# A change to a kernel

A Trainium2 kernel in raw Bass. Each change is traced through the code before it is run; then its result is given, and at the end why.

## The inputs

From the reference program:

~~~python
kernel_name = 'mk_adj_preln_d2_adj_128_95fbd6'
_drawn_inputs = setup_inputs
def setup_inputs(seed: int = 0):
    np.random.seed(seed)
    _w = jnp.asarray
    def _rec_inputs():
        import jax
        import jax.numpy as jnp
        _gk = jax.random.key(seed)
        x = -0.000929 + 1 * jax.random.normal(jax.random.fold_in(_gk, 1), (8192, 128), jnp.float32)
        _a = jax.random.bernoulli(jax.random.fold_in(_gk, 2), 0.00195312, (8192, 8192))
        _a = jnp.logical_or(_a, jnp.swapaxes(_a, -1, -2))
        _a = jnp.logical_or(_a, jnp.eye(8192, dtype=bool))
        adj = _a.astype(jnp.int32)
        return x, adj
    x, adj = _rec_inputs()
    def _L0_gnn_setup():
        import jax
        import jax.numpy as jnp
        import numpy as np
        from jax import lax
        N = 8192
        F = 128
        CHUNK = 64
        key = jax.random.key(seed)
        kx, ka = jax.random.split(key)
        X = jax.random.normal(kx, (N, F), dtype=jnp.float32)
        adj = jax.random.randint(ka, (N, N), 0, 2, dtype=jnp.int32)
        return {'X': X, 'adj': adj}
    _L0_gnn_all = _L0_gnn_setup()
    _L0_gnn_in = {k: v for k, v in _L0_gnn_all.items() if k in ()}
    del _L0_gnn_all
    def _L1_gnn_setup():
        import jax, jax.numpy as jnp
        import numpy as np
        NEG_INF = -9000000000000000.0
        ALPHA = 0.2
        key = jax.random.key(seed)
        k1, k2, k3, k4 = jax.random.split(key, 4)
        N, F_IN, H, D = (8192, 128, 4, 32)
        h = jax.random.normal(k1, (N, F_IN), dtype=jnp.float32)
        adj = jax.random.randint(k2, (N, N), 0, 2, dtype=jnp.int32)
        W = jax.random.normal(k3, (F_IN, H * D), dtype=jnp.float32) * (1.0 / np.sqrt(F_IN))
        a = jax.random.normal(k4, (1, H, 2 * D), dtype=jnp.float32)
        return {'h': h, 'adj': adj, 'W': W, 'a': a}
    _L1_gnn_all = _L1_gnn_setup()
    _L1_gnn_in = {k: v for k, v in _L1_gnn_all.items() if k in ('W', 'a', )}
    del _L1_gnn_all
    return {
        "x": x,
        "adj": adj,
        "L1_gnn_W": _L1_gnn_in["W"],
        "L1_gnn_a": _L1_gnn_in["a"],
    }
def setup_inputs(seed=0):
    import zlib
    import numpy as np
    out = dict(_drawn_inputs(seed))
    spreads = {}
    factors = {}
    for name, (base, spread) in spreads.items():
        noise = np.random.default_rng([zlib.crc32(name.encode()), seed]).standard_normal(out[name].shape)
        drawn = base * np.exp(spread * noise) if base else spread * noise
        out[name] = jnp.asarray(drawn.astype(out[name].dtype))
    for name, factor in factors.items():
        out[name] = (out[name] * factor).astype(out[name].dtype)
    return out
~~~

## The kernel

This version passes the check below. Parts that the changes do not touch are left out, as marked.

~~~python
from contextlib import ExitStack
import concourse.bass as bass
import concourse.mybir as mybir
NODES = 8192
FEAT = 128
HEADS = 4
HDIM = FEAT // HEADS
ROWS = 128
TILES = NODES // ROWS
CHUNK = 128
CHUNKS = NODES // CHUNK
SLOTS = 64
ROUNDS = SLOTS // 8
GROW = FEAT + HEADS
WINDOW = 8
PLACES = WINDOW * ROWS
LEAD = WINDOW + 2
COUNT, NODE, NODE1 = SLOTS, SLOTS + 1, SLOTS + 2
RECORD = SLOTS + 3
LEVELS = [*range(26, 46), 48, 52, 56, 60, 64]
DIGIT = 128
BLOCK = SLOTS
BLOCKS = NODES // BLOCK
EPS = 1e-5
SLOPE = 0.2
MASKED = 9.0e15
PAD_SCORE = -1.0e17
ALL = 16
def gnn_program(nc, x, adj, weight, attn, out):
    f32, bf16, i32, u32 = mybir.dt.float32, mybir.dt.bfloat16, mybir.dt.int32, mybir.dt.uint32
    ALU, ACT, AX = mybir.AluOpType, mybir.ActivationFunctionType, mybir.AxisListType
    node_table = nc.dram_tensor("node_table", (NODES + 1, FEAT), f32).ap()
    attn_table = nc.dram_tensor("attn_table", (NODES + 1, GROW), f32).ap()
    mid = nc.dram_tensor("mid", (NODES, FEAT), f32).ap()
    ctx = ExitStack()
    with ctx:
        def sb(name, shape, dt=f32):
            return ctx.enter_context(nc.sbuf_tensor(name, shape, dt))
        def ps(name, shape):
            return ctx.enter_context(nc.psum_tensor(name, shape, f32))
        def sem(name):
            return ctx.enter_context(nc.semaphore(name))
        adj_in = [sb(f"adj_in{b}", [ROWS, NODES], i32) for b in range(2)]
        keys = sb("keys", [ROWS, NODES], bf16)
        gath = [sb(f"gath{b}", [ROWS, SLOTS, GROW]) for b in range(2)]
# ... lines 46 to 64 left out
        x_t = [sb(f"x_t{b}", [ROWS, FEAT]) for b in range(2)]
        mid_t = [sb(f"mid_t{b}", [ROWS, FEAT]) for b in range(2)]
        row_t = [sb(f"row_t{b}", [ROWS, GROW]) for b in range(2)]
        src_score = sb("src_score", [ROWS, TILES, HEADS])
        nb_max = sb("nb_max", [ROWS, FEAT])
        bn = sb("bn", [ROWS, 6])
        mean_var = sb("mean_var", [ROWS, 2])
        std = sb("std", [ROWS, 1])
        rstd = sb("rstd", [ROWS, 1])
        shift = sb("shift", [ROWS, 1])
        normed = sb("normed", [ROWS, FEAT])
        normed_T = sb("normed_T", [FEAT, ROWS])
        stat = sb("stat", [ROWS, TILES])
        stat_r = sb("stat_r", [ROWS, TILES])
        eps_t = sb("eps_t", [ROWS, 1])
        quarter = sb("quarter", [ROWS, 1])
        ones = sb("ones", [ROWS, ROWS])
        ident = sb("ident", [ROWS, ROWS])
        w_cat = sb("w_cat", [FEAT, FEAT + 2 * HEADS])
        w_T = sb("w_T", [FEAT, FEAT])
        a_blocks = sb("a_blocks", [FEAT, 2 * HEADS])
        pad_row = sb("pad_row", [1, GROW])
        score = sb("score", [ROWS, HEADS, SLOTS])
        prob = sb("prob", [ROWS, HEADS, SLOTS])
        peak = sb("peak", [ROWS, HEADS])
        total = sb("total", [ROWS, HEADS])
        agg = sb("agg", [ROWS, FEAT])
        neg = sb("neg", [ROWS, FEAT])
        neg_exp = sb("neg_exp", [ROWS, FEAT])
        pos = sb("pos", [ROWS, FEAT])
        out_t = [sb(f"out_t{b}", [ROWS, FEAT]) for b in range(2)]
        bad = sb("bad", [ROWS, TILES])
        empty = sb("empty", [ROWS, TILES])
        bad_row = sb("bad_row", [ROWS, 1])
        bad_count = sb("bad_count", [1, 1], i32)
        peak_new = sb("peak_new", [ROWS, HEADS])
        rescale = sb("rescale", [ROWS, HEADS])
        part = sb("part", [ROWS, FEAT])
        part_sum = sb("part_sum", [ROWS, HEADS])
        p_keys = ps("p_keys", [ROWS, PLACES])
        p_sorted = ps("p_sorted", [ROWS, WINDOW, ROWS])
        p_T = ps("p_T", [FEAT, ROWS])
        p_row = ps("p_row", [ROWS, FEAT + 2 * HEADS])
        p_w = ps("p_w", [FEAT, FEAT])
        p_small = ps("p_small", [FEAT, 2 * HEADS + 1])
        p_a = p_small[:, 0:2 * HEADS]
        p_bad = p_small[0:1, 2 * HEADS:]
        weights_loaded = sem("weights_loaded")
        a_zeroed = sem("a_zeroed")
        a_loaded = sem("a_loaded")
        all_x_loaded = sem("all_x_loaded")
        const_made = sem("const_made")
        pad_made = sem("pad_made")
        setup = sem("setup")
        var_made = sem("var_made")
        std_made = sem("std_made")
        nodes_normed = sem("nodes_normed")
        nodes_relued = sem("nodes_relued")
        nodes_stored = sem("nodes_stored")
        wT_done = sem("wT_done")
        wT_copied = sem("wT_copied")
        wa_done = sem("wa_done")
        w_ready = sem("w_ready")
        adj_loaded = [sem(f"adj_loaded{b}") for b in range(2)]
        cast_done = sem("cast_done")
        squares_done = sem("squares_done")
        keys_used = sem("keys_used")
        build_step = sem("build_step")
        diag_made = sem("diag_made")
# ... lines 134 to 182 left out
        adj_rows = adj.rearrange("(t p) n -> t p n", p=ROWS)
# ... lines 184 to 189 left out
        all_x = gath[0][:, 0:TILES, 0:FEAT]
        all_sq = gath[1][:, 0:TILES, 0:FEAT]
        class Tile:
            def __init__(self, v, j):
                self.v, self.j = v, j
                self.number = WINDOW * v + j
                self.half = (WINDOW // 2) * v + j // 2
                self.b, self.s, self.k = j % 2, j % 4, j % WINDOW
                self.window = v + j // WINDOW
            def plus(self, d):
                return Tile(self.v, self.j + d)
        def tile_of(rows, t):
            return rows[bass.ds(t, 1), :, :].rearrange("o p f -> (o p) f")
        def column(tensor, t):
            return tensor[:, bass.ds(t, 1), :].rearrange("p o c -> p (o c)")
        def stepper(engine, semaphore):
            count = [0]
            engine.sem_clear(semaphore)
            def step(ins):
                count[0] += 1
                ins.then_inc(semaphore, 1)
                engine.wait_ge(semaphore, count[0])
            return step
        def steps(engine, body):
            for j in range(LEAD):
                body(Tile(0, j), None)
            turns = (TILES - 2 * WINDOW) // WINDOW
            with engine.Fori(0, turns) as v:
                for j in range(WINDOW):
                    body(Tile(v, j + LEAD), Tile(v, j))
            for j in range(turns * WINDOW, TILES):
                body(Tile(0, j + LEAD) if j + LEAD < TILES else None, Tile(0, j))
        def sorted_tiles(engine, body, per_turn=WINDOW):
            with engine.Fori(0, TILES // WINDOW - 1) as v:
                for j in range(WINDOW):
                    body(Tile(v, j))
            for j in range(TILES - WINDOW, TILES):
                body(Tile(0, j))
        def level_of(slot):
            return max([level for level in LEVELS if level <= slot], default=0)
        def by_level(engine, length, levels, body):
            if len(levels) == 1:
                body(levels[0])
                return
            mid_level = len(levels) // 2
            with engine.If(length <= levels[mid_level - 1]):
                by_level(engine, length, levels[:mid_level], body)
            with engine.Else():
                by_level(engine, length, levels[mid_level:], body)
        def longest(engine, s):
            return engine.value_load(stage[s][0:1, COUNT:COUNT + 1], min_val=0, max_val=SLOTS)
        @block.sync
        def _(sp):
            sp.sem_inc(squares_done, 2)
            sp.dma_start(all_x, x.rearrange("(t p) f -> p t f", p=ROWS)).then_inc(all_x_loaded, ALL)
            sp.dma_start(w_cat[:, 0:FEAT], weight).then_inc(weights_loaded, ALL)
            sp.wait_ge(a_zeroed, 1)
            for h in range(HEADS):
                for col, lo in ((h, HDIM), (HEADS + h, 0)):
                    sp.dma_start(a_blocks[h * HDIM:(h + 1) * HDIM, col:col + 1],
                                 attn[0, h, lo:lo + HDIM].unsqueeze(1)).then_inc(a_loaded, ALL)
            def load_adj(n):
                sp.wait_ge(squares_done, n.number + 1)
                sp.dma_start(adj_in[n.b][:], tile_of(adj_rows, n.number)).then_inc(adj_loaded[n.b], ALL)
            for j in range(2):
                load_adj(Tile(0, j))
            sp.wait_ge(nodes_relued, 1)
            sp.dma_start(node_table[1:NODES + 1, :].rearrange("(t p) f -> p t f", p=ROWS), all_x).then_inc(nodes_stored, ALL)
            def turn(n, q):
                if n is not None and not (isinstance(n.v, int) and n.number + 2 >= TILES):
                    load_adj(n.plus(2))
                if q is not None:
                    sp.wait_ge(mid_made, q.number + 1)
                    sp.dma_start(tile_of(mid_rows, q.number), mid_t[q.b][:]).then_inc(mid_stored[q.b], ALL)
            steps(sp, turn)
            for b in range(2):
                sp.wait_ge(mid_stored[b], ALL * (1 + TILES // 2))
            sp.wait_ge(verdict, 1)
            bad_rows = sp.value_load(bad_count[0:1, 0:1], min_val=0, max_val=ROWS)
            with sp.If(bad_rows == 0):
                sp.sem_inc(out_made, 2)
                def load_mid(q):
                    sp.wait_ge(out_made, q.number + 1)
                    sp.dma_start(mid_t[q.b][:], tile_of(mid_rows, q.number)).then_inc(mid_loaded[q.b], ALL)
                sorted_tiles(sp, load_mid)
            with sp.Else():
                def dense_blocks(t_all, rows_of, width):
                    with sp.Fori(0, BLOCKS // 2) as c2:
                        for b in range(2):
                            n = t_all * BLOCKS + 2 * c2 + b
                            sp.wait_ge(dense_free, n + 1)
                            src = rows_of[bass.ds(2 * c2 + b, 1), :, :].rearrange("o k f -> (o k) f")
                            sp.dma_start(gath[b][:, :, 0:width], src.unsqueeze(0).to_broadcast([ROWS, BLOCK, width])).then_inc(dense_loaded[b], ALL)
                for b in range(2):
                    sp.wait_ge(scattered[b], ALL * (1 + TILES // 2))
                with sp.Fori(0, TILES) as t:
                    sp.wait_ge(dense_mask_free, t + 1)
                    sp.dma_start(adj_in[0][:], tile_of(adj_rows, t)).then_inc(dense_adj_loaded, ALL)
                    sp.dma_start(x_t[0][:], tile_of(x_rows, t)).then_inc(dense_x_loaded, ALL)
                    dense_blocks(t, node_blocks, FEAT)
                    sp.wait_ge(mid_made, t + TILES + 1)
                    sp.dma_start(tile_of(mid_rows, t), mid_t[0][:]).then_inc(mid_stored[0], ALL)
                    sp.wait_ge(row_made, t + TILES + 1)
                    sp.dma_start(tile_of(attn_rows, t), row_t[0][:]).then_inc(dense_row_stored, ALL)
                sp.wait_ge(mid_stored[0], ALL * (1 + TILES // 2 + TILES))
                sp.wait_ge(dense_row_stored, ALL * (1 + TILES))
                with sp.Fori(0, TILES) as t:
                    sp.wait_ge(dense_mask_free, t + TILES + 1)
                    sp.dma_start(adj_in[0][:], tile_of(adj_rows, t)).then_inc(dense_adj_loaded, ALL)
                    sp.dma_start(mid_t[0][:], tile_of(mid_rows, t)).then_inc(mid_loaded[0], ALL)
                    dense_blocks(t + TILES, attn_blocks, GROW)
                    sp.wait_ge(out_made, t + 1)
                    sp.dma_start(tile_of(out_rows, t), out_t[0][:]).then_inc(dense_out_stored, ALL)
                sp.wait_ge(dense_out_stored, ALL * (1 + TILES))
        @block.gpsimd
        def _(pool):
            pool.memset(a_blocks[:], 0.0).then_inc(a_zeroed, 1)
            def numbers(tensor, pattern, base, step):
                pool.iota(tensor, pattern=pattern, base=base, channel_multiplier=step,
                          allow_small_or_imprecise_dtypes=True).then_inc(const_made, 1)
# ... lines 310 to 316 left out
            pool.affine_select(out=ident[:], in_=ident[:], compare_op=ALU.not_equal, fill=1.0, base=0,
                               pattern=[[-1, ROWS]], channel_multiplier=1).then_inc(const_made, 1)
            pool.memset(eps_t[:], EPS).then_inc(const_made, 1)
            pool.memset(quarter[:], -0.25).then_inc(const_made, 1)
            pool.memset(ones[:], 1.0).then_inc(const_made, 1)
            pool.memset(pad_row[:, 0:FEAT], 0.0).then_inc(pad_made, 1)
            pool.memset(pad_row[:, FEAT:GROW], PAD_SCORE).then_inc(pad_made, 1)
            pool.wait_ge(pad_made, 2)
            pool.dma_start(node_table[0:1, :], pad_row[:, 0:FEAT]).then_inc(scattered[0], ALL)
            pool.dma_start(attn_table[0:1, :], pad_row[:, :]).then_inc(scattered[1], ALL)
            pool.wait_ge(nodes_stored, ALL)
            for b in range(2):
                pool.wait_ge(scattered[b], ALL)
            def gather_row(dst, table, s, col, done):
                pool.indirect_dma_start(dst, None, table, bass.IndirectOffsetOnAxis(ap=stage[s][:, col:col + 1], axis=0)).then_inc(done, ALL)
            def gather(table, width, q, done):
                length = longest(pool, q.s)
                def slots_from(first):
                    if first == SLOTS:
                        return
                    with pool.If(length > level_of(first)):
                        end = min(first + 8, SLOTS)
                        for k in range(first, end):
                            if level_of(k) == level_of(first):
                                gather_row(gath[q.b][:, k, 0:width], table, q.s, k, done)
                                continue
                            with pool.If(length > level_of(k)):
                                gather_row(gath[q.b][:, k, 0:width], table, q.s, k, done)
                            with pool.Else():
                                pool.nop()
                        slots_from(end)
                    with pool.Else():
                        pool.nop()
                for k in range(LEVELS[0]):
                    gather_row(gath[q.b][:, k, 0:width], table, q.s, k, done)
                slots_from(LEVELS[0])
            def gather_max(q):
                pool.wait_ge(buffers_free, q.number + 1)
                pool.sem_inc(pool_holds, 1)
                pool.wait_ge(list_ready, q.number + 1)
                pool.sem_inc(pool_holds, 1)
                gather_row(x_t[q.b][:], x, q.s, NODE, gathered[q.b])
                gather(node_table, FEAT, q, gathered[q.b])
            def scatter_row(q):
                pool.wait_ge(row_made, q.number + 1)
                pool.sem_inc(pool_holds, 1)
                pool.indirect_dma_start(attn_table, bass.IndirectOffsetOnAxis(ap=stage[q.s][:, NODE1:NODE1 + 1], axis=0),
                                        row_t[q.b][:], None).then_inc(scattered[q.b], ALL)
            def turn(q):
                if not (isinstance(q.v, int) and q.number == TILES - 1):
                    gather_max(q.plus(1))
                scatter_row(q)
            gather_max(Tile(0, 0))
            sorted_tiles(pool, turn)
            pool.wait_ge(verdict, 1)
            bad_rows = pool.value_load(bad_count[0:1, 0:1], min_val=0, max_val=ROWS)
            with pool.If(bad_rows == 0):
                for b in range(2):
                    pool.wait_ge(scattered[b], ALL * (1 + TILES // 2))
                def gather_attn(q):
                    pool.wait_ge(attn_buffers_free, q.number + 1)
                    pool.sem_inc(pool_holds, 1)
                    pool.wait_ge(stage_ready, q.number + 1)
                    pool.sem_inc(pool_holds, 1)
                    gather(attn_table, GROW, q, attn_gathered[q.b])
                def scatter_out(q):
                    pool.wait_ge(out_ready, q.number + 1)
                    pool.sem_inc(pool_holds, 1)
                    pool.indirect_dma_start(out, bass.IndirectOffsetOnAxis(ap=stage[q.s][:, NODE:NODE + 1], axis=0),
                                            out_t[q.b][:], None).then_inc(scattered[q.b], ALL)
                def attn_turn(q):
                    if not (isinstance(q.v, int) and q.number == TILES - 1):
                        gather_attn(q.plus(1))
                    scatter_out(q)
# ... lines 391 to 397 left out
        def _(pe):
            pe.wait_ge(const_made, 10)
            pe.wait_ge(weights_loaded, ALL)
            nc.tensor.transpose(p_w[:], w_cat[:, 0:FEAT], ident[:]).then_inc(wT_done, 1)
            pe.wait_ge(wT_copied, 1)
            pe.wait_ge(a_loaded, ALL * 2 * HEADS)
            nc.tensor.matmul(p_a, w_T[:], a_blocks[:], start=True, stop=True).then_inc(wa_done, 1)
            pe.wait_ge(w_ready, 1)
            def sort_window(w):
                pe.wait_ge(diag_made, w + 1)
                diag = key_diag.rearrange("p k r -> p (k r)")
                for c in range(0, PLACES, 512):
                    last = nc.tensor.matmul(p_keys[:, c:c + 512], ones[:], diag[:, c:c + 512], start=True, stop=True)
                last.then_inc(keys_spread, 1)
                pe.wait_ge(records_made, w + 1)
                pe.wait_ge(onehots_made, w + 1)
                terms = [(k, d) for k in range(WINDOW) for d in range(2)]
                for q in range(WINDOW):
                    for k, d in terms:
                        last = nc.tensor.matmul(p_sorted[:, q, 0:RECORD], onehot[:, k, q * ROWS:(q + 1) * ROWS],
                                                digits[d][:, k, :], start=(k, d) == terms[0], stop=(k, d) == terms[-1])
                last.then_inc(sorted_done, 1)
            def project(s):
                pe.wait_ge(tile_normed, s + 1)
                nc.tensor.transpose(p_T[:], normed[:], ident[:]).then_inc(transposed, 1)
                pe.wait_ge(T_copied, s + 1)
                nc.tensor.matmul(p_row[:], normed_T[:], w_cat[:], start=True, stop=True).then_inc(projected, 1)
            def turn(n, q):
                if n is not None and n.k == WINDOW - 1:
                    sort_window(n.window)
                if q is not None:
                    project(q.number)
            steps(pe, turn)
            pe.wait_ge(bad_row_made, 1)
            nc.tensor.matmul(p_bad, bad_row[:], ones[:, 0:1], start=True, stop=True).then_inc(bad_summed, 1)
            pe.wait_ge(verdict, 1)
            bad_rows = pe.value_load(bad_count[0:1, 0:1], min_val=0, max_val=ROWS)
            with pe.If(bad_rows == 0):
                pe.nop()
            with pe.Else():
                with pe.Fori(0, TILES) as t:
                    project(t + TILES)
        @block.scalar
        def _(act):
            act.sem_inc(keys_used, 1)
            act.sem_inc(records_made, 1)
            act.wait_ge(const_made, 10)
            act.wait_ge(wT_done, 1)
            nc.scalar.activation(w_T[:], p_w[:], ACT.Copy).then_inc(wT_copied, 1)
            act.wait_ge(wa_done, 1)
            act.wait_ge(weights_loaded, ALL)
            nc.scalar.activation(w_cat[:, FEAT:], p_a, ACT.Copy).then_inc(w_ready, 1)
            act.wait_ge(var_made, 1)
            nc.scalar.activation(stat_r[:], stat[:], ACT.Sqrt, bias=eps_t[:], scale=1.0 / FEAT).then_inc(std_made, 1)
            def cast(n):
                act.wait_ge(adj_loaded[n.b], ALL * (n.half + 1))
                act.wait_ge(keys_used, n.number + 1)
                nc.scalar.activation(keys[:], adj_in[n.b][:], ACT.Copy).then_inc(cast_done, 1)
            def square(n):
                act.wait_ge(cast_done, n.number + 1)
                nc.scalar.activation(adj_in[n.b][:].bitcast(f32), adj_in[n.b][:], ACT.Square, bias=quarter[:],
                                     accum_out=square_sum[:, bass.ds(n.number, 1)]).then_inc(squares_done, 1)
            def norm_and_row(t, s, b, stored, value):
                act.wait_ge(tile_var, s + 1)
                nc.scalar.activation(std[:], mean_var[:, 1:2], ACT.Sqrt, bias=eps_t[:]).then_inc(tile_std, 1)
                act.wait_ge(shift_made, s + 1)
                nc.scalar.activation(normed[:], mid_t[b][:], ACT.Relu, bias=shift[:], scale=rstd[:]).then_inc(tile_normed, 1)
                act.wait_ge(transposed, s + 1)
                nc.scalar.activation(normed_T[:], p_T[:], ACT.Copy).then_inc(T_copied, 1)
                act.wait_ge(projected, s + 1)
                act.wait_ge(stored, value)
                nc.scalar.activation(row_t[b][:], p_row[:, 0:GROW], ACT.Copy)
                nc.scalar.activation(column(src_score, t), p_row[:, GROW:], ACT.Copy).then_inc(row_made, 1)
            cast(Tile(0, 0))
            square(Tile(0, 0))
            act.wait_ge(nodes_normed, 1)
            nc.scalar.activation(all_x, all_x, ACT.Relu).then_inc(nodes_relued, 1)
            def turn(n, q):
                more = n is not None and not (isinstance(n.v, int) and n.number + 1 >= TILES)
                if more:
                    cast(n.plus(1))
                if n is not None and n.k == WINDOW - 1:
                    act.wait_ge(sorted_done, n.window + 2)
                    nc.scalar.activation(records[:, bass.ds(n.window * WINDOW, WINDOW), :], p_sorted[:, :, 0:RECORD],
                                         ACT.Copy).then_inc(records_made, 1)
                if q is not None:
                    norm_and_row(q.number, q.number, q.b, scattered[q.b], ALL * (q.half + 1))
                if more:
                    square(n.plus(1))
            steps(act, turn)
            act.wait_ge(verdict, 1)
            bad_rows = act.value_load(bad_count[0:1, 0:1], min_val=0, max_val=ROWS)
            def elu_exp(t):
                act.wait_ge(neg_made, t + 1)
                nc.scalar.activation(neg_exp[:], neg[:], ACT.Exp).then_inc(neg_exped, 1)
            with act.If(bad_rows == 0):
                with act.Fori(0, TILES) as t:
                    act.wait_ge(score_made, t + 1)
                    nc.scalar.activation(prob[:], score[:], ACT.Exp).then_inc(prob_made, 1)
                    elu_exp(t)
            with act.Else():
                act.sem_inc(dense_row_stored, ALL)
                for b in range(2):
                    act.wait_ge(scattered[b], ALL * (1 + TILES // 2))
                with act.Fori(0, TILES) as t:
                    norm_and_row(t, t + TILES, 0, dense_row_stored, ALL * (t + 1))
                with act.Fori(0, TILES) as t:
                    with act.Fori(0, BLOCKS) as c:
                        act.wait_ge(dense_score, t * BLOCKS + c + 1)
                        nc.scalar.activation(prob[:], score[:], ACT.Exp)
                        nc.scalar.activation(rescale[:], peak[:], ACT.Exp).then_inc(dense_exp, 1)
                    elu_exp(t)
        @block.vector
        def _(dve):
            V = nc.vector
            dve.sem_inc(buffers_free, 2)
            dve.sem_inc(sorted_done, 1)
            for b in range(2):
                dve.sem_inc(mid_stored[b], ALL)
            step = stepper(dve, setup)
            step(V.memset(score[:], 0.0))
            dve.wait_ge(all_x_loaded, ALL)
            step(V.tensor_reduce(stat[:], all_x, AX.X, ALU.add))
            step(V.tensor_scalar(stat[:], stat[:], 1.0 / FEAT, None, ALU.mult))
            mean_b = stat[:].unsqueeze(2).to_broadcast([ROWS, TILES, FEAT])
            step(V.tensor_tensor(all_x, all_x, mean_b, ALU.subtract))
            step(V.tensor_tensor(all_sq, all_x, all_x, ALU.mult))
            V.tensor_reduce(stat[:], all_sq, AX.X, ALU.add).then_inc(var_made, 1)
            dve.wait_ge(std_made, 1)
            step(V.reciprocal(stat_r[:], stat_r[:]))
            rstd_b = stat_r[:].unsqueeze(2).to_broadcast([ROWS, TILES, FEAT])
            V.tensor_tensor(all_x, all_x, rstd_b, ALU.mult).then_inc(nodes_normed, 1)
            dve.wait_ge(const_made, 10)
            def build(n):
                step = stepper(dve, build_step)
                dve.wait_ge(cast_done, n.number + 1)
                by_chunk = keys[:].rearrange("p (c n) -> p c n", n=CHUNK)
                step(V.tensor_tensor(by_chunk, by_chunk,
                                     column_number[:].unsqueeze(1).to_broadcast([ROWS, CHUNKS, CHUNK]), ALU.mult))
                for c in range(CHUNKS):
                    last = V.max(cand[:, c, :], by_chunk[:, c, :])
                last.then_inc(keys_used, 1)
                dve.wait_ge(keys_used, n.number + 2)
                base_b = chunk_base[:].unsqueeze(2).to_broadcast([ROWS, CHUNKS, 8])
                step(V.scalar_tensor_tensor(cand_base, cand, 0.0, base_b, ALU.is_gt, ALU.mult))
                step(V.tensor_tensor(cand, cand, cand_base, ALU.add))
                flat = cand.rearrange("p c k -> p (c k)")
                for r in range(ROUNDS):
                    eight = built[:, n.k, 8 * r:8 * r + 8]
                    step(V.max(eight, flat))
                    if r < ROUNDS - 1:
                        step(V.match_replace(flat, eight, flat, 0.0))
                step(V.tensor_scalar(is_nb[:], built[:, n.k, 0:SLOTS], 0.0, 0.0, ALU.is_gt, ALU.add,
                                     accum_out=built[:, n.k, COUNT:COUNT + 1]))
            def rank_window(w):
                step = stepper(dve, build_step)
                first = w * WINDOW
                V.tensor_copy(listed[:, bass.ds(first, WINDOW)], built[:, :, COUNT])
                V.tensor_copy(built[:, :, NODE:NODE1 + 1], node_number[:, bass.ds(first, WINDOW), :])
                step(V.scalar_tensor_tensor(sort_key[:], built[:, :, COUNT], float(PLACES), tie[:], ALU.mult, ALU.add))
                dve.wait_ge(sorted_done, w + 1)
                V.tensor_tensor(key_diag, ident[:].unsqueeze(1).to_broadcast([ROWS, WINDOW, ROWS]),
                                sort_key[:].unsqueeze(2).to_broadcast([ROWS, WINDOW, ROWS]), ALU.mult).then_inc(diag_made, 1)
                dve.wait_ge(keys_spread, w + 1)
                for k in range(WINDOW):
                    last = V.tensor_scalar(onehot[:, k, :], p_keys[:], sort_key[:, k:k + 1], 0.0, ALU.is_gt, ALU.add,
                                           accum_out=place[:, k:k + 1])
                step(last)
                for k in range(WINDOW):
                    V.tensor_scalar(onehot[:, k, :], place_number[:], place[:, k:k + 1], None, ALU.is_equal)
                step(V.tensor_copy(built_int, built[:]))
                for d, bits in enumerate((NODES * 2 - DIGIT, DIGIT - 1)):
                    step(V.tensor_scalar(digit_int, built_int, bits, None, ALU.bitwise_and))
                    step(V.tensor_copy(digits[d][:], digit_int))
                dve.sem_inc(onehots_made, 1)
            def stage_record(q):
                dve.wait_ge(records_made, q.window + 2)
                if not (isinstance(q.v, int) and q.number < 4):
                    dve.wait_ge(scattered[q.b], ALL * q.half)
                V.tensor_copy(stage[q.s][:], column(records, q.number)).then_inc(list_ready, 1)
            def post(s, b, stored_before, step):
                dve.wait_ge(mid_stored[b], stored_before)
                V.tensor_tensor(mid_t[b][:], x_t[b][:], nb_max[:], ALU.add).then_inc(mid_made, 1)
                dve.wait_ge(mid_made, s + 1)
                step(V.bn_stats(bn[:], mid_t[b][:]))
                V.bn_aggr(mean_var[:], bn[:]).then_inc(tile_var, 1)
                dve.wait_ge(tile_std, s + 1)
                step(V.reciprocal(rstd[:], std[:]))
                V.scalar_tensor_tensor(shift[:], mean_var[:, 0:1], -1.0, rstd[:], ALU.mult, ALU.mult).then_inc(shift_made, 1)
            expected = [dve.alloc_register(f"expected{b}") for b in range(2)]
            for b in range(2):
                dve.reg_mov(expected[b], 0)
            def landed(b, done, dmas):
                dve.reg_add(expected[b], expected[b], ALL * dmas)
                dve.wait_ge(done, dve.snap(expected[b]))
                dve.sem_inc(dve_holds, 1)
            def maximum(q):
                step = stepper(dve, post_step)
                dve.wait_ge(list_ready, q.number + 1)
                dve.sem_inc(dve_holds, 1)
                length = longest(dve, q.s)
                def with_slots(slots):
                    landed(q.b, gathered[q.b], slots + 1)
                    V.tensor_reduce(nb_max[:], gath[q.b][:, 0:slots, 0:FEAT].rearrange("p k f -> p f k"),
                                    AX.X, ALU.max).then_inc(max_made, 1)
                by_level(dve, length, LEVELS, with_slots)
                dve.wait_ge(max_made, q.number + 1)
                post(q.number, q.b, ALL * (q.half + 1), step)
                dve.wait_ge(mid_made, q.number + 1)
                dve.sem_inc(buffers_free, 1)
            def turn(n, q):
                if n is not None:
                    build(n)
                    if n.k == WINDOW - 1:
                        rank_window(n.window)
                if q is None:
                    if isinstance(n.v, int) and n.number == WINDOW - 1:
                        for j in range(2):
                            stage_record(Tile(0, j))
                    return
                if not (isinstance(q.v, int) and q.number + 2 >= TILES):
                    stage_record(q.plus(2))
                maximum(q)
            steps(dve, turn)
            step = stepper(dve, check_step)
            dve.wait_ge(squares_done, TILES + 2)
            step(V.tensor_scalar(bad[:], listed[:], 0.5, NODES / 16, ALU.mult, ALU.add))
            step(V.tensor_tensor(bad[:], bad[:], square_sum[:], ALU.not_equal))
            step(V.tensor_scalar(empty[:], listed[:], 0.0, None, ALU.is_equal))
            step(V.tensor_tensor(bad[:], bad[:], empty[:], ALU.max))
            step(V.tensor_reduce(bad_row[:], bad[:], AX.X, ALU.max))
            dve.sem_inc(bad_row_made, 1)
            dve.wait_ge(bad_summed, 1)
            V.tensor_copy(bad_count[:], p_bad).then_inc(verdict, 1)
            dve.wait_ge(verdict, 1)
            bad_rows = dve.value_load(bad_count[0:1, 0:1], min_val=0, max_val=ROWS)
            def finish(t, b, step, stored, value):
                step(V.reciprocal(total[:], total[:]))
                agg_h = agg[:].rearrange("p (h d) -> p h d", h=HEADS)
                step(V.tensor_tensor(agg_h, agg_h, total[:].unsqueeze(2).to_broadcast([ROWS, HEADS, HDIM]), ALU.mult))
                V.tensor_scalar(neg[:], agg[:], 0.0, None, ALU.min).then_inc(neg_made, 1)
                step(V.scalar_tensor_tensor(pos[:], agg[:], 0.0, mid_t[b][:], ALU.max, ALU.add))
                dve.wait_ge(neg_exped, t + 1)
                dve.wait_ge(stored, value)
                return V.scalar_tensor_tensor(out_t[b][:], neg_exp[:], -1.0, pos[:], ALU.add, ALU.add)
            def scores(t, b, slots, step):
                dst = gath[b][:, 0:slots, FEAT:GROW].rearrange("p k h -> p h k")
                e = score[:, :, 0:slots]
                step(V.tensor_tensor(e, dst, column(src_score, t).unsqueeze(2).to_broadcast([ROWS, HEADS, slots]), ALU.add))
                step(V.scalar_tensor_tensor(e, e, SLOPE, e, ALU.mult, ALU.max))
            def weigh(b, slots, step, into):
                g = gath[b][:, 0:slots, 0:FEAT]
                w = prob[:, :, 0:slots].rearrange("p h k -> p k h").unsqueeze(3).to_broadcast([ROWS, slots, HEADS, HDIM])
                g_h = g.rearrange("p k (h d) -> p k h d", h=HEADS)
                step(V.tensor_tensor(g_h, g_h, w, ALU.mult))
                return V.tensor_reduce(into[:], g.rearrange("p k f -> p f k"), AX.X, ALU.add)
            with dve.If(bad_rows == 0):
# ... lines 655 to 657 left out
                def stage_list(q):
                    dve.wait_ge(scattered[q.b], ALL * (TILES // 2 + q.half))
                    V.tensor_copy(stage[q.s][:], column(records, q.number)).then_inc(stage_ready, 1)
                def attend(q):
                    t, b = q.number, q.b
# ... lines 663 to 665 left out
                    def with_slots(slots):
                        step = stepper(dve, attn_step)
                        landed(b, attn_gathered[b], slots)
                        e = score[:, :, 0:slots]
                        scores(t, b, slots, step)
                        step(V.tensor_reduce(peak[:], e, AX.X, ALU.max))
                        V.tensor_tensor(e, e, peak[:].unsqueeze(2).to_broadcast([ROWS, HEADS, slots]), ALU.subtract).then_inc(score_made, 1)
                        dve.wait_ge(prob_made, t + 1)
                        V.tensor_reduce(total[:], prob[:, :, 0:slots], AX.X, ALU.add)
                        weigh(b, slots, step, agg).then_inc(agg_made, 1)
# ... lines 676 to 687 left out
                def attn_turn(q):
                    if not (isinstance(q.v, int) and q.number + 2 >= TILES):
                        stage_list(q.plus(2))
                    attend(q)
                sorted_tiles(dve, attn_turn)
            with dve.Else():
# ... lines 694 to 717 left out
                with dve.Fori(0, TILES) as t:
# ... lines 719 to 724 left out
                    with dve.Fori(0, BLOCKS // 2) as c2:
                        for b in range(2):
# ... lines 727 to 738 left out
                            V.tensor_tensor(score[:], score[:], peak_new[:].unsqueeze(2).to_broadcast([ROWS, HEADS, BLOCK]),
                                            ALU.subtract).then_inc(dense_score, 1)
                            dve.wait_ge(dense_exp, n + 1)
                            step(V.tensor_reduce(part_sum[:], prob[:], AX.X, ALU.add))
# ... lines 743 to 752 left out
def kernel(x, adj, L1_gnn_W, L1_gnn_a):
    import numpy as np
    import concourse.bacc as bacc
    from concourse.bass_utils import run_bass_kernel_spmd
    arrays = {"x": np.asarray(x), "adj": np.asarray(adj), "weight": np.asarray(L1_gnn_W), "attn": np.asarray(L1_gnn_a)}
    nc = bacc.Bacc("TRN2", target_bir_lowering=False, num_devices=1)
    args = [nc.dram_tensor(n, a.shape, mybir.dt.from_np(a.dtype), kind="ExternalInput").ap() for n, a in arrays.items()]
    out = nc.dram_tensor("out", (NODES, FEAT), mybir.dt.float32, kind="ExternalOutput").ap()
    gnn_program(nc, *args, out)
    return run_bass_kernel_spmd(nc, [arrays], core_ids=[0]).results[0]["out"]
~~~

## The check

Each version is built for the chip and then run in the instruction-level simulator with its race detector on. The run must end, and the outputs must be finite and agree with the reference within bounds. A version can fail by a data race, a semaphore race, a deadlock, NaN or inf, wrong values, a read of memory that it has not written, or a refusal by the build. The simulator fills memory that was never written with NaN and refuses most reads of bytes that still belong to an earlier tile.

## Change 1, to the kernel above

~~~diff
--- before.py
+++ after.py
@@ -14,7 +14,7 @@
 GROW = FEAT + HEADS
 WINDOW = 8
 PLACES = WINDOW * ROWS
-LEAD = WINDOW + 2
+LEAD = WINDOW + 1
 COUNT, NODE, NODE1 = SLOTS, SLOTS + 1, SLOTS + 2
 RECORD = SLOTS + 3
 LEVELS = [*range(26, 46), 48, 52, 56, 60, 64]
@@ -74,7 +74,7 @@
         shift = sb("shift", [ROWS, 1])
         normed = sb("normed", [ROWS, FEAT])
         normed_T = sb("normed_T", [FEAT, ROWS])
-        stat = sb("stat", [ROWS, TILES])
+        sums, neg_mean, var_sums, shifts = (sb(name, [ROWS, TILES]) for name in ("sums", "neg_mean", "var_sums", "shifts"))
         stat_r = sb("stat_r", [ROWS, TILES])
         eps_t = sb("eps_t", [ROWS, 1])
         quarter = sb("quarter", [ROWS, 1])
@@ -99,7 +99,7 @@
         bad_count = sb("bad_count", [1, 1], i32)
         peak_new = sb("peak_new", [ROWS, HEADS])
         rescale = sb("rescale", [ROWS, HEADS])
-        part = sb("part", [ROWS, FEAT])
+        part = pos
         part_sum = sb("part_sum", [ROWS, HEADS])
         p_keys = ps("p_keys", [ROWS, PLACES])
         p_sorted = ps("p_sorted", [ROWS, WINDOW, ROWS])
@@ -118,7 +118,9 @@
         setup = sem("setup")
         var_made = sem("var_made")
         std_made = sem("std_made")
-        nodes_normed = sem("nodes_normed")
+        sums_made = sem("sums_made")
+        neg_mean_made = sem("neg_mean_made")
+        shifts_made = sem("shifts_made")
         nodes_relued = sem("nodes_relued")
         nodes_stored = sem("nodes_stored")
         wT_done = sem("wT_done")
@@ -241,19 +243,19 @@
         @block.sync
         def _(sp):
             sp.sem_inc(squares_done, 2)
+            def load_adj(n):
+                sp.wait_ge(squares_done, n.number + 1)
+                sp.dma_start(adj_in[n.b][:], tile_of(adj_rows, n.number)).then_inc(adj_loaded[n.b], ALL)
+            load_adj(Tile(0, 0))
             sp.dma_start(all_x, x.rearrange("(t p) f -> p t f", p=ROWS)).then_inc(all_x_loaded, ALL)
+            load_adj(Tile(0, 1))
             sp.dma_start(w_cat[:, 0:FEAT], weight).then_inc(weights_loaded, ALL)
             sp.wait_ge(a_zeroed, 1)
             for h in range(HEADS):
                 for col, lo in ((h, HDIM), (HEADS + h, 0)):
                     sp.dma_start(a_blocks[h * HDIM:(h + 1) * HDIM, col:col + 1],
                                  attn[0, h, lo:lo + HDIM].unsqueeze(1)).then_inc(a_loaded, ALL)
-            def load_adj(n):
-                sp.wait_ge(squares_done, n.number + 1)
-                sp.dma_start(adj_in[n.b][:], tile_of(adj_rows, n.number)).then_inc(adj_loaded[n.b], ALL)
-            for j in range(2):
-                load_adj(Tile(0, j))
-            sp.wait_ge(nodes_relued, 1)
+            sp.wait_ge(nodes_relued, TILES // 4)
             sp.dma_start(node_table[1:NODES + 1, :].rearrange("(t p) f -> p t f", p=ROWS), all_x).then_inc(nodes_stored, ALL)
             def turn(n, q):
                 if n is not None and not (isinstance(n.v, int) and n.number + 2 >= TILES):
@@ -330,7 +332,6 @@
             def gather_row(dst, table, s, col, done):
                 pool.indirect_dma_start(dst, None, table, bass.IndirectOffsetOnAxis(ap=stage[s][:, col:col + 1], axis=0)).then_inc(done, ALL)
             def gather(table, width, q, done):
-                length = longest(pool, q.s)
                 def slots_from(first):
                     if first == SLOTS:
                         return
@@ -349,6 +350,7 @@
                         pool.nop()
                 for k in range(LEVELS[0]):
                     gather_row(gath[q.b][:, k, 0:width], table, q.s, k, done)
+                length = longest(pool, q.s)
                 slots_from(LEVELS[0])
             def gather_max(q):
                 pool.wait_ge(buffers_free, q.number + 1)
@@ -442,13 +444,25 @@
             act.sem_inc(keys_used, 1)
             act.sem_inc(records_made, 1)
             act.wait_ge(const_made, 10)
-            act.wait_ge(wT_done, 1)
-            nc.scalar.activation(w_T[:], p_w[:], ACT.Copy).then_inc(wT_copied, 1)
-            act.wait_ge(wa_done, 1)
-            act.wait_ge(weights_loaded, ALL)
-            nc.scalar.activation(w_cat[:, FEAT:], p_a, ACT.Copy).then_inc(w_ready, 1)
-            act.wait_ge(var_made, 1)
-            nc.scalar.activation(stat_r[:], stat[:], ACT.Sqrt, bias=eps_t[:], scale=1.0 / FEAT).then_inc(std_made, 1)
+            def over_tiles(body, done):
+                with act.Fori(0, TILES // 4) as v:
+                    for j in range(4):
+                        last = body(4 * v + j)
+                    last.then_inc(done, 1)
+            def input_sums():
+                act.wait_ge(all_x_loaded, ALL)
+                over_tiles(lambda t: nc.scalar.activation(column(all_sq, t), column(all_x, t), ACT.Copy,
+                                                          accum_out=sums[:, bass.ds(t, 1)]), sums_made)
+            def input_variances():
+                act.wait_ge(neg_mean_made, 1)
+                over_tiles(lambda t: nc.scalar.activation(column(all_sq, t), column(all_x, t), ACT.Square, bias=neg_mean[:, bass.ds(t, 1)],
+                                                          accum_out=var_sums[:, bass.ds(t, 1)]), var_made)
+                act.wait_ge(var_made, TILES // 4)
+                nc.scalar.activation(stat_r[:], var_sums[:], ACT.Sqrt, bias=eps_t[:], scale=1.0 / FEAT).then_inc(std_made, 1)
+            def input_normed():
+                act.wait_ge(shifts_made, 1)
+                over_tiles(lambda t: nc.scalar.activation(column(all_x, t), column(all_x, t), ACT.Relu, bias=shifts[:, bass.ds(t, 1)],
+                                                          scale=stat_r[:, bass.ds(t, 1)]), nodes_relued)
             def cast(n):
                 act.wait_ge(adj_loaded[n.b], ALL * (n.half + 1))
                 act.wait_ge(keys_used, n.number + 1)
@@ -468,14 +482,22 @@
                 act.wait_ge(stored, value)
                 nc.scalar.activation(row_t[b][:], p_row[:, 0:GROW], ACT.Copy)
                 nc.scalar.activation(column(src_score, t), p_row[:, GROW:], ACT.Copy).then_inc(row_made, 1)
+            def join_weights():
+                act.wait_ge(wT_done, 1)
+                nc.scalar.activation(w_T[:], p_w[:], ACT.Copy).then_inc(wT_copied, 1)
+                act.wait_ge(wa_done, 1)
+                act.wait_ge(weights_loaded, ALL)
+                nc.scalar.activation(w_cat[:, FEAT:], p_a, ACT.Copy).then_inc(w_ready, 1)
             cast(Tile(0, 0))
+            input_sums()
             square(Tile(0, 0))
-            act.wait_ge(nodes_normed, 1)
-            nc.scalar.activation(all_x, all_x, ACT.Relu).then_inc(nodes_relued, 1)
+            meanwhile = {0: input_variances, 1: input_normed, 2: join_weights}
             def turn(n, q):
                 more = n is not None and not (isinstance(n.v, int) and n.number + 1 >= TILES)
                 if more:
                     cast(n.plus(1))
+                if q is None and n.number in meanwhile:
+                    meanwhile[n.number]()
                 if n is not None and n.k == WINDOW - 1:
                     act.wait_ge(sorted_done, n.window + 2)
                     nc.scalar.activation(records[:, bass.ds(n.window * WINDOW, WINDOW), :], p_sorted[:, :, 0:RECORD],
@@ -516,18 +538,15 @@
                 dve.sem_inc(mid_stored[b], ALL)
             step = stepper(dve, setup)
             step(V.memset(score[:], 0.0))
-            dve.wait_ge(all_x_loaded, ALL)
-            step(V.tensor_reduce(stat[:], all_x, AX.X, ALU.add))
-            step(V.tensor_scalar(stat[:], stat[:], 1.0 / FEAT, None, ALU.mult))
-            mean_b = stat[:].unsqueeze(2).to_broadcast([ROWS, TILES, FEAT])
-            step(V.tensor_tensor(all_x, all_x, mean_b, ALU.subtract))
-            step(V.tensor_tensor(all_sq, all_x, all_x, ALU.mult))
-            V.tensor_reduce(stat[:], all_sq, AX.X, ALU.add).then_inc(var_made, 1)
-            dve.wait_ge(std_made, 1)
-            step(V.reciprocal(stat_r[:], stat_r[:]))
-            rstd_b = stat_r[:].unsqueeze(2).to_broadcast([ROWS, TILES, FEAT])
-            V.tensor_tensor(all_x, all_x, rstd_b, ALU.mult).then_inc(nodes_normed, 1)
             dve.wait_ge(const_made, 10)
+            def input_means():
+                dve.wait_ge(sums_made, TILES // 4)
+                V.tensor_scalar(neg_mean[:], sums[:], -1.0 / FEAT, None, ALU.mult).then_inc(neg_mean_made, 1)
+            def input_shifts():
+                step = stepper(dve, setup)
+                dve.wait_ge(std_made, 1)
+                step(V.reciprocal(stat_r[:], stat_r[:]))
+                V.tensor_tensor(shifts[:], neg_mean[:], stat_r[:], ALU.mult).then_inc(shifts_made, 1)
             def build(n):
                 step = stepper(dve, build_step)
                 dve.wait_ge(cast_done, n.number + 1)
@@ -611,13 +630,15 @@
                     if n.k == WINDOW - 1:
                         rank_window(n.window)
                 if q is None:
-                    if isinstance(n.v, int) and n.number == WINDOW - 1:
+                    if n.number in (0, 1):
+                        (input_means, input_shifts)[n.number]()
+                    if n.number == WINDOW - 1:
                         for j in range(2):
                             stage_record(Tile(0, j))
                     return
+                maximum(q)
                 if not (isinstance(q.v, int) and q.number + 2 >= TILES):
                     stage_record(q.plus(2))
-                maximum(q)
             steps(dve, turn)
             step = stepper(dve, check_step)
             dve.wait_ge(squares_done, TILES + 2)
~~~

### Trace

1. Hunks in order.
 - `LEAD` goes from 10 to 9, which changes every trip of `steps`.
 - `stat` becomes `sums, neg_mean, var_sums, shifts`, each [128, 64] f32.
 - `part = pos` makes one buffer serve two names.
 - Semaphore `nodes_normed` goes; `sums_made`, `neg_mean_made` and `shifts_made` come.
 - SP: `load_adj` for tiles 0 and 1 moves around the x load, and the wait on `nodes_relued` becomes 16.
 - Pool: `longest` moves behind the first 26 gathers.
 - ACT: the input norm runs per tile, through `over_tiles` on `all_x` and `all_sq`; `input_sums` comes before `square(0)`, and the rest hangs in `meanwhile` on turns 0, 1 and 2.
 - DVE: `input_means` and `input_shifts` run after builds 0 and 1.
 - DVE: `stage_record` moves behind `maximum`.

2. `LEAD` = 9. The lead gives n = 0..8. `turns` = (64-16)/8 = 6. The loop pairs n = 8v+j+9 with q = 8v+j: first trip n=9/q=0, middle v=3, j=0 n=33/q=24, last v=5, j=7 n=56/q=47. The tail runs q=48..63 with n=57..63 for q=48..54, then None. Each n appears once. `k`, `b` and `window` come from j+9; at j=6, j+9=15 gives k=7 and window v+1, which is correct.

3. Are records present when staged? Tile 8 is staged at q=6, in the turn where n=15. DVE runs `build(15)`, `rank_window(1)`, `maximum(6)`, then waits `records_made` >= 3. ACT in that turn waits `sorted_done` 3 and makes the third increment (one initial, two windows). PE needs `onehots_made` 2, given by `rank_window(1)`. The shorter lead is sufficient.

4. Moved `stage_record`. `maximum(0)` wants `list_ready` 1 and `maximum(1)` wants 2; both come from the staging at n=7. After `maximum(0)`, tile 2 is staged, giving 3 before `maximum(2)`. For q+2=4, slot 0 is rewritten after `scattered[0]` >= 16*2, meaning the pad row plus the scatter of tile 0. Pool reaches that scatter after `gather_max(1)`, whose record is already there. No cycle appears.

5. Moved `longest` on Pool. `length` is assigned before `slots_from(LEVELS[0])` is called, so the closure finds it. The read precedes that tile's scatter on Pool, and DVE overwrites the slot only after `scattered`. This closes.

6. `part = pos`. In the printed code `pos` is written and read only in `finish`; the dense block lines that use `part` are left out. The printed lines show no overlap in lifetime. Net growth in SBUF is 1024 - 256 - 512 = 256 bytes per partition, small.

7. Arithmetic of the new norm. `neg_mean` = -sum/128. Square of x + `neg_mean` is summed, and Sqrt of sum/128 + eps gives std. DVE takes the reciprocal, and `shifts` = `neg_mean`*rstd. Relu(x*rstd + shift) equals the old result. Each semaphore gets 64/4 = 16 increments, matching `TILES // 4`. ScalarE computes func(scale*in + bias), and scale and bias may be [128,1] operands, as the Trainium skill (ScalarE: Activation LUTs) states. `stat_r` has a writer before each reader through `std_made`, `step` and `shifts_made`.

8. Buffer reuse: `all_sq` sits in `gath[1]`. Its last writes come before `var_made` 16, before `std_made`, before `nodes_relued`; Pool gathers only after `nodes_stored`. That ordering would hold.

9. Who lets ACT reach the norm? Start with SP. It issues the loads of tiles 0 and 1, which need `squares_done` 1 and 2 and have the initial 2. It issues the x load, the weights and the attn blocks, then halts at `sp.wait_ge(nodes_relued, TILES // 4)`. `steps(sp, turn)` comes after that wait, and `load_adj(n.plus(2))` for tile 2 is inside its first turn.

10. ACT by hand. `cast(0)` needs `adj_loaded[0]` >= 16, which comes. `input_sums` makes `sums_made` 16. `square(0)` brings `squares_done` to 3. Turn n=0: `cast(1)` needs `adj_loaded[1]` >= 16 and `keys_used` >= 2, given by `build(0)`. `meanwhile[0]` waits `neg_mean_made`, which DVE gives after `build(0)`; it runs and signals `std_made`. `square(1)` brings `squares_done` to 4.

11. Turn n=1 on ACT: `more` is true, so `cast(n.plus(1))` = `cast(Tile(0, 2))` comes first. It waits `adj_loaded[0]` >= `ALL * (n.half + 1)`; half = 2//2 = 1, so 32. Only the tile 0 load has incremented it, so it stands at 16. The second increment is the load of tile 2. The call `meanwhile[n.number]()` with `input_normed` stands below this cast in the same turn.

12. Is there another source? `nodes_relued` is incremented only in `input_normed`, by `over_tiles`. `adj_loaded[0]` is incremented only in `load_adj`, whose calls are tiles 0 and 1 and those in `turn`. ACT's stream is in order, so its wait for 32 blocks `input_normed`. SP waits for 16 relu groups before it issues tile 2. The old code did the relu before `steps(act, turn)`, so the chain did not exist there.

13. The other engines stop behind it. DVE does `build(1)` and `input_shifts`, then `build(2)` waits `cast_done` 3, held at 2. Pool waits `nodes_stored`. PE finishes the weight transpose, then waits `wT_copied`, which belongs to `join_weights` at turn 2. None of them can raise `nodes_relued` or `adj_loaded[0]`.

14. Remaining place: `column(all_x, t)` merges a unit dimension whose step is 132 with 128 contiguous values. The unit dimension adds no address, so the access stays inside one row of 64*132 elements; whether the builder's merge takes it is not shown.

15. Weighing. The cycle SP (`nodes_relued` >= 16) to ACT (`cast(2)`, `adj_loaded[0]` >= 32) to SP (load of tile 2) is met on every schedule, early in the run, before any gather. The accesses before it have ordering in the printed lines. The unit merge is only a small doubt at build time. The forecast is a hang.

Verdict before the run: it deadlocks (chance of passing: 3 in 100).

### Result

The version deadlocked.

~~~text
DeadlockException: Deadlock detected!
simulate(): machine quiescent with 17 timeline(s) still parked — deadlock:
  core 0 I-13139: parked on SemWait { wait: SyncWait { sync_type: semaphore, id: 115, ant_name: Some("wT_copied"), wait_mode: sem_ge_imm, wait_value: Some(1), wait_reg: None }, receive_overhead_ns: 12 }
  core 0 I-13856: parked on SemWait { wait: SyncWait { sync_type: semaphore, id: 118, ant_name: Some("adj_loaded0"), wait_mode: sem_ge_imm, wait_value: Some(32), wait_reg: None }, receive_overhead_ns: 4 }
  core 0 I-14770: parked on SemWait { wait: SyncWait { sync_type: semaphore, id: 120, ant_name: Some("cast_done"), wait_mode: sem_ge_imm, wait_value: Some(3), wait_reg: None }, receive_overhead_ns: 7 }
[cut]
~~~

## Trying a fix

Steps 9 to 12 found it: the parked waits on `adj_loaded0` 32, `cast_done` 3 and `wT_copied` 1 fit that cycle; the message is cut before SP. A repair must issue tile 2 before `nodes_relued`; moving the store keeps ACT's new order.

~~~diff
--- before.py
+++ after.py
@@ -256,9 +256,10 @@
                     sp.dma_start(a_blocks[h * HDIM:(h + 1) * HDIM, col:col + 1],
                                  attn[0, h, lo:lo + HDIM].unsqueeze(1)).then_inc(a_loaded, ALL)
-            sp.wait_ge(nodes_relued, TILES // 4)
-            sp.dma_start(node_table[1:NODES + 1, :].rearrange("(t p) f -> p t f", p=ROWS), all_x).then_inc(nodes_stored, ALL)
             def turn(n, q):
                 if n is not None and not (isinstance(n.v, int) and n.number + 2 >= TILES):
                     load_adj(n.plus(2))
+                if q is None and n.number == 1:
+                    sp.wait_ge(nodes_relued, TILES // 4)
+                    sp.dma_start(node_table[1:NODES + 1, :].rearrange("(t p) f -> p t f", p=ROWS), all_x).then_inc(nodes_stored, ALL)
                 if q is not None:
                     sp.wait_ge(mid_made, q.number + 1)
~~~

SP now issues tiles 2 and 3 on `squares_done` 3 and 4, which `square(0)` and `square(1)` supply before `input_normed`. ACT passes `cast(2)`, finishes the relu groups and releases the store; tile 4 waits for `square(2)`, which comes later anyway. `n.number == 1` holds only in the lead, so the store is issued once. The risk is a later fault from the shorter lead or the moved `stage_record`; its counts appear to close. Chance of passing: 86 in 100.

The patched version passed the check.

The pass confirms that the cycle is gone and that the shorter lead and moved `stage_record` also hold in this run; the patched version was not run on a chip. The patch cures the fault and gives up no part of the change. "A repair must issue tile 2 before `nodes_relued`" is too strong: calling `input_normed` above ACT's `cast(n.plus(1))` would also break the cycle, at the cost of their new order.

## Why change 1 failed

The deciding rule is this: each engine's stream runs its waits in order, so a wait also holds back every later increment and load of that engine. In the original kernel the relu stood before ACT's `steps`, so SP's wait for `nodes_relued` before its own `steps` was safe there.

A chip would hang too. The Trainium skill (Debugging Trainium Hangs) lists an unsatisfiable set of semaphore waits as a cause. The chip was not run.

The trace in hindsight. The forecast of the trace was right. Steps 9 to 12 decided it, and step 13 names the other three engines, DVE, Pool and PE, that stop behind the cycle.

Step 7 is false in "Each semaphore gets 64/4 = 16 increments": `sums_made`, `var_made` and `nodes_relued` get 16, while `neg_mean_made`, `std_made` and `shifts_made` get 1 each, as their waits ask.

Step 6 left the dense lines that use `part = pos` unread. The dense branch runs only where `bad_rows` is not 0, which the printed inputs, with about 33 neighbours a row against 64 slots, make unlikely, so the pass is no evidence that this hunk is safe. Step 14 left the merge in `column(all_x, t)` open. The first result settles that for the build, since the program was built and simulated, and the patched version passed with it.

To carry over. When work is moved behind another wait, check whether the increment which that wait needs stands, in another engine's stream, behind a wait for the moved work, directly or through further engines. Here the load of tile 2 stood behind SP's wait for the relu.
